# A change to a kernel

A Trainium2 kernel in raw Bass. Each change is traced through the code before it is run; then its result is given, and at the end why.

## The inputs

The reference program's inputs, by name, type and shape:

~~~text
x: float32 [128, 64, 128]
ctx_1024: float32 [128, 64, 128]
L0_xattn_Wk_w: float32 [128, 128]
L0_xattn_Wk_b: float32 [128]
L0_xattn_Wq_w: float32 [128, 128]
L0_xattn_Wq_b: float32 [128]
L0_xattn_Wv_w: float32 [128, 128]
L0_xattn_Wv_b: float32 [128]
L0_xattn_Wo_w: float32 [128, 128]
L0_xattn_Wo_b: float32 [128]
L0_ffn_qweights: int32 [6, 128, 128]
L0_ffn_scales: float32 [6, 128, 8]
L0_ffn_biases: float32 [6, 128]
L0_ffn_lora_a: float32 [6, 32, 128]
L0_ffn_lora_b: float32 [6, 128, 32]
L0_ffn_ln_gamma: float32 [3, 128]
L0_ffn_ln_beta: float32 [3, 128]
~~~

## The kernel

This version passes the check below. Parts that the changes do not touch are left out, as marked.

~~~python
from contextlib import ExitStack
import concourse.bass as bass
from concourse import mybir
F32 = mybir.dt.float32
F16 = mybir.dt.float16
BF16 = mybir.dt.bfloat16
I32 = mybir.dt.int32
ALU = mybir.AluOpType
ACT = mybir.ActivationFunctionType
AX_X = mybir.AxisListType.X
AX_XY = mybir.AxisListType.XY
BATCH, SEQ, D = 128, 64, 128
HEADS = 16
DH = D // HEADS
TOKENS = BATCH * SEQ
P = 128
TILE = P
CHUNK = 512
TPC = CHUNK // TILE
ADJ = 2
BANDS = HEADS // ADJ
NCHUNK = TOKENS // CHUNK
PPC = CHUNK // (2 * SEQ)
GROUPS = 4
SLOTS = HEADS // GROUPS
# ... lines 26 to 33 left out
STACK_DMAS = SLOTS + 2
ROW_BQ, ROW_BK, ROW_BV, ROW_BO = 0, 1, 2, 3
ROW_BL = 4
ROW_GAMMA = ROW_BL + NLIN
ROW_BETA = ROW_GAMMA + NBLK
# ... lines 39 to 45 stand in the diff
    ctx_t = ctx_in.rearrange("b s d -> (b s) d").rearrange("(c t p) d -> c p t d", t=TPC, p=P)
    out_t = out.rearrange("b s d -> (b s) d").rearrange("(c t p) d -> c p t d", t=TPC, p=P)
    x_pt = x.rearrange("b s d -> (b s) d").rearrange("(c t p) d -> p c t d", t=TPC, p=P)
    q_dram = nc.dram_tensor("q_parts", [NCHUNK, P, 2, 2 * CHUNK], F16, kind="Internal").ap()
    k_dram = nc.dram_tensor("k_parts", [NCHUNK, P, 2, CHUNK], F16, kind="Internal").ap()
    with ExitStack() as es:
# ... lines 52 to 57 left out
        ident = sb("ident", [P, P])
# ... lines 59 to 61 left out
        w_in = {k: sb("w_in_" + k, [P, P]) for k in "qkvo"}
# ... lines 63 to 70 left out
        wq_c = sb("wq_c", [P, P])
# ... lines 72 to 96 left out
        x_all = sb("x_all", [P, NCHUNK, TPC, D])
        ctx_sb = [sb(f"ctx_sb{i}", [P, TPC, D]) for i in range(2)]
# ... lines 99 to 113 left out
        att_t = [sb(f"att_t{i}", [P, 2, CHUNK // 2]) for i in range(2)]
# ... lines 115 to 125 left out
        wo_ps = ps("wo_ps", [P, CHUNK])
        work0 = ps("work0", [P, CHUNK])
        work1 = ps("work1", [P, CHUNK])
        bank = [score_ps[0][:, 0:CHUNK], score_ps[0][:, CHUNK:], score_ps[1][:, 0:CHUNK], score_ps[1][:, CHUNK:],
                att_ps[:, :], wo_ps[:, :], work0[:, :], work1[:, :]]
        s_wk_load = sem("s_wk_load")
# ... lines 132 to 138 left out
        s_wq = sem("s_wq")
# ... lines 140 to 144 left out
        s_tr = sem("s_tr")
        s_wready = sem("s_wready")
        s_pick = sem("s_pick")
        s_deq = sem("s_deq")
        s_lbt_ps = sem("s_lbt_ps")
        s_lbt = sem("s_lbt")
# ... lines 151 to 160 left out
        s_ctxin = [sem(f"s_ctxin{i}") for i in range(2)]
# ... lines 162 to 164 left out
        s_xln = sem("s_xln")
        s_xln_ps = sem("s_xln_ps")
# ... lines 167 to 175 left out
        h_xln, h_xln_ps, h_xln_t = sem("h_xln"), sem("h_xln_ps"), sem("h_xln_t")
        h_q_ps, h_q_hi, h_q_rest, h_q_lo = sem("h_q_ps"), sem("h_q_hi"), sem("h_q_rest"), sem("h_q_lo")
        h_stack, h_k_stack = sem("h_stack"), sem("h_k_stack")
# ... lines 179 to 182 left out
        s_wo = sem("s_wo")
# ... lines 184 to 204 left out
        def live(c):
            return not isinstance(c, int) or 0 <= c < NCHUNK
        def some(count):
            return not isinstance(count, int) or count > 0
        def band(head):
# ... lines 210 to 218 stand in the diff
            for c in range(2):
                body(c, c % 2, c // 2)
            with eng.Fori(1, 6) as i:
                body(2 * i, 0, i)
                body(2 * i + 1, 1, i)
            for c in range(12, NCHUNK + 2):
                body(c, c % 2, c // 2)
        def steps(eng, body):
            for t in range(FIRST_STEP, 8):
                body(t, t % 2)
            with eng.Fori(4, 7) as i:
                body(2 * i, 0)
                body(2 * i + 1, 1)
            for t in range(14, NCHUNK + STAGES - 1):
                body(t, t % 2)
        def layer_bank(i):
            return bank[4 + i // 4][:, P * (i % 4):P * (i % 4 + 1)]
        def half_columns(u):
            return slice(2 * TILE * u, 2 * TILE * (u + 1))
        def first_layer_bank(v, t, par):
            if v == 1 and isinstance(t, int) and t < FIRST_STEP:
                return bank[6 if t == 2 else 2]
            return bank[(5 if par else 2) if v == 1 else 3 - v]
# ... lines 242 to 245 left out
        def transpose_bank(v, t, par):
            if isinstance(t, int) and t < FIRST_STEP:
                return bank[3]
            return (None, bank[2 if par else 5], bank[4], bank[3])[v]
        def second_layer_bank(v, t):
            return bank[6] if isinstance(t, int) and t < FIRST_STEP else (None, bank[4], bank[3])[v]
        block = es.enter_context(nc.Block())
        @block.sync
        def _(sp):
            def store_q(k, par):
                sp.wait_ge(s_q_lo, k + 1)
                sp.dma_start(q_dram[k], parts[par][:, 0, :, :].rearrange("f l t -> f (l t)").unsqueeze(1)
                             .broadcast_to([P, 2, 2 * CHUNK])).then_inc(s_q_out, 16)
            def store_k(k, par):
                sp.wait_ge(s_k_lo, k + 1)
                sp.dma_start(k_dram[k], parts[par][:, 1, :, :]).then_inc(s_k_out, 16)
            def gather_q(k, par):
                sp.wait_ge(s_q_out, 16 * k)
                src = q_dram[k].rearrange("(g s j) a (l t) -> s (j a l) g t", g=GROUPS, s=SLOTS, l=2)
                for s in range(SLOTS):
                    r = ROWS_PER_SLOT * s
                    sp.dma_start(q_stack[par][r:r + ROWS_PER_SLOT, :, s % 2, :], src[s]).then_inc(s_stack[par], 16)
            def gather_k(k, par):
                sp.wait_ge(s_k_out, 16 * (k + 1))
                src = k_dram[k].rearrange("(g r) l t -> (r l) g t", g=GROUPS)
                for a in range(2):
                    sp.dma_start(k_stack[par][a:P:2, :, :], src).then_inc(s_stack[par], 16)
            def store_first_q(u, l, done):
                sp.wait_ge(done, 1)
                dst = q_dram[0].rearrange("f a (l t) -> f a l t", l=2)[:, :, l, half_columns(u)]
                src = parts[0][:, 0, l, half_columns(u)].unsqueeze(1).broadcast_to([P, 2, 2 * TILE])
                sp.dma_start(dst, src).then_inc(h_q_out[u], 16)
            def gather_first_q(u, stack):
                sp.wait_ge(h_q_out[u], 16 * 2)
                src = q_dram[0].rearrange("(g s j) a (l t) -> s (j a l) g t", g=GROUPS, s=SLOTS, l=2)
                for s in range(SLOTS):
                    r = ROWS_PER_SLOT * s
                    sp.dma_start(q_stack[0][r:r + ROWS_PER_SLOT, :, s % 2, half_columns(u)],
# ... lines 284 to 291 stand in the diff
                    sp.dma_start(w_in[k][:, :], src).then_inc(s_vo_load, 16)
                sp.dma_start(lb_in[:, :, :], lb.rearrange("l o r -> o l r")).then_inc(s_fload, 16)
                sp.dma_start(la_in[:, :, :], la.rearrange("l r d -> r l d")).then_inc(s_fload, 16)
                sp.dma_start(qw_in[:, :, :], qw.rearrange("l o d -> o l d")).then_inc(s_fload, 16)
                sp.dma_start(qs_in[:, :, :], qs.rearrange("l o s -> o l s")).then_inc(s_fload, 16)
                sp.dma_start(x_all[:, 2:4, :, :], x_pt[:, 2:4, :, :]).then_inc(s_xin[2], 16)
# ... lines 298 to 302 left out
                sp.wait_ge(s_const, 4)
                gather_first_q(0, h_stack)
                gather_first_q(1, s_stack[0])
                sp.wait_ge(s_ctx_ps, 1)
                sp.dma_start(ctx_sb[0][:, :, :], ctx_t[2]).then_inc(s_ctxin[0], 16)
                store_k(1, 1)
                store_q(1, 1)
                sp.wait_ge(s_ctx_ps, 2)
                sp.dma_start(ctx_sb[1][:, :, :], ctx_t[3]).then_inc(s_ctxin[1], 16)
                gather_k(1, 1)
                sp.wait_ge(s_const, 7)
                gather_q(1, 1)
            def chunk(c, par, half):
                if live(c + 2):
                    store_q(c + 2, par)
                if live(c + 4):
                    sp.wait_ge(s_ctx_ps, c + 3)
                    sp.dma_start(ctx_sb[par][:, :, :], ctx_t[c + 4]).then_inc(s_ctxin[par], 16)
                    sp.dma_start(x_all[:, c + 4, :, :], x_t[c + 4]).then_inc(s_xnext[par], 16)
                if live(c + 2):
                    sp.wait_ge(s_scores, PPC * (c + 1))
# ... lines 324 to 326 left out
            def step(t, par):
                k = t - 7
                if live(k):
                    sp.wait_ge(p_out, k + 1)
                    sp.dma_start(out_t[k], x_all[:, k, :, :]).then_inc(s_store, 16)
            prologue()
            chunks(sp, chunk)
            steps(sp, step)
            sp.wait_ge(s_store, 16 * NCHUNK)
        @block.gpsimd
        def _(pool):
            nc.gpsimd.memset(ident[:, :], 0.0).then_inc(s_const, 1)
            pool.wait_ge(s_const, 1)
            nc.gpsimd.affine_select(out=ident[:, :], in_=ident[:, :], compare_op=ALU.not_equal, fill=1.0, base=0,
# ... lines 341 to 346 left out
            def first_scale(k):
                pool.wait_ge(s_veps, k + 1)
                if some(k):
                    pool.wait_ge(s_xln, k)
                input_scale()
            def input_variance(k):
                pool.wait_ge(s_bn, k + 1)
                pool.wait_ge(s_xln, k)
# ... lines 355 to 367 left out
            def prologue():
                first_scale(0)
                pool.wait_ge(s_const, 2)
                nc.gpsimd.tensor_scalar(centre[:, :], ident[:, :], -1.0 / D, None, ALU.add).then_inc(s_const, 1)
# ... lines 372 to 377 left out
            def chunk(c, par, half):
                for p in range(PPC):
                    n = PPC * c + p
                    mc = c - (p == 0)
                    if live(mc):
                        m = n - 1
                        pool.wait_ge(s_rz, m + 1)
                        e = probs[(p - 1) % 4]
                        by_query = rz[(p - 1) % 4][:, :].unsqueeze(1).unsqueeze(3)
                        nc.gpsimd.tensor_tensor(e[:, :, :, :], e[:, :, :, :],
                                                by_query.broadcast_to([P, BANDS, SEQ, ADJ]),
# ... lines 389 to 395 stand in the diff
                                        ALU.pow).then_inc(p_rs[v], 1)
            def step(t, par):
                for v, k in ((3, t - 6), (2, t - 4)):
# ... lines 399 to 421 left out
            steps(pool, step)
        @block.vector
        def _(dve):
# ... lines 425 to 438 left out
            def centred_query_weights():
                dve.wait_ge(s_wq_load, 16)
                nc.vector.tensor_reduce(wq_sum[:, :], w_in["q"][:, :], AX_X, ALU.add).then_inc(s_wq, 1)
                dve.wait_ge(s_wq, 1)
                nc.vector.tensor_scalar(wq_mean[:, :], wq_sum[:, :], -2.0 / D, None, ALU.mult).then_inc(s_wq, 1)
                dve.wait_ge(s_wq, 2)
                nc.vector.tensor_scalar(wq_c[:, :], w_in["q"][:, :], 2.0, wq_mean[:, :], ALU.mult,
                                        ALU.add).then_inc(s_wq, 1)
            def identities():
                dve.wait_ge(s_const, 2)
                nc.vector.tensor_copy(ident_bf[:, :], ident[:, :]).then_inc(s_cast, 1)
                nc.vector.tensor_scalar(neg_ident[:, :], ident[:, :], -1.0, None, ALU.mult).then_inc(s_cast, 1)
            def pick_columns():
                dve.wait_ge(s_const, 2)
                nc.vector.tensor_tensor(pick_a[:, :], ident[:, 0:NROWS], ident[:, 32:32 + NROWS], ALU.add).then_inc(s_pick, 1)
# ... lines 454 to 456 left out
                nc.vector.tensor_tensor(pick[:, :], pick_a[:, :], ident[:, 64:64 + NROWS], ALU.add).then_inc(s_pick, 1)
# ... lines 458 to 460 left out
            def bias_columns():
                dve.wait_ge(s_row_load, 16 * 7)
                nc.vector.tensor_copy(rows_h[:, :].rearrange("p (h j) -> p h j", j=DH),
                                      rows[:, :].rearrange("p (j h) -> p h j", j=DH)).then_inc(s_wperm, 1)
# ... lines 465 to 480 left out
            def output_weights():
                dve.wait_ge(s_zero, 2)
                dve.wait_ge(s_vo_load, 16 * 2)
                wo_cols = w_in["o"][:, :].rearrange("p (j o u) -> p o u j", o=2, u=8)
# ... lines 485 to 494 left out
            def first_key_parts():
                dve.wait_ge(s_wready, 4)
# ... lines 497 to 512 left out
            def low_rank_rows():
                dve.wait_ge(s_lbt_ps, 2)
                nc.vector.tensor_copy(lb_t[:, 0:4, :].rearrange("r l p -> r (l p)"), bank[0][0:RANK, :])
                nc.vector.tensor_copy(lb_t[:, 4:NLIN, :].rearrange("r l p -> r (l p)"),
                                      bank[1][0:RANK, 0:2 * P]).then_inc(s_lbt, 1)
            def effective_weights():
                dve.wait_ge(s_deq, 2)
                dve.wait_ge(s_lora, 2)
                nc.vector.tensor_tensor(w_eff[:, 0:4, :], bank[4].rearrange("p (l d) -> p l d", d=D), w_deq[:, 0:4, :],
                                        ALU.add).then_inc(s_weff, 1)
                nc.vector.tensor_tensor(w_eff[:, 4:NLIN, :], bank[5][:, 0:2 * P].rearrange("p (l d) -> p l d", d=D),
                                        w_deq[:, 4:NLIN, :], ALU.add).then_inc(s_weff, 1)
                dve.wait_ge(s_weff, 1)
                nc.vector.tensor_reduce(fold[:, 0:1], w_eff[:, 0, :], AX_X, ALU.add).then_inc(s_fold, 1)
                dve.wait_ge(s_fold, 1)
                dve.wait_ge(s_wready, 4)
                nc.vector.tensor_tensor(fold[:, 1:2], cols[:, ROW_BL:ROW_BL + 1], fold[:, 0:1],
                                        ALU.subtract).then_inc(s_fold, 1)
                dve.wait_ge(s_fold, 2)
                nc.vector.tensor_scalar(fold[:, 2:3], fold[:, 1:2], 1.0 / D, None, ALU.mult).then_inc(s_fold, 1)
                dve.wait_ge(s_fold, 3)
                nc.vector.tensor_scalar(w_eff[:, 0, :], w_eff[:, 0, :], fold[:, 2:3], None,
                                        ALU.add).then_inc(s_weff, 1)
# ... lines 536 to 574 left out
                dve.wait_ge(p_mv[1], 2 * k + 2)
                nc.vector.scalar_tensor_tensor(ve2[1][:, lo:hi], ag[:, 1, :], 1.0 / D, ag[:, 3, :], ALU.mult,
                                               ALU.add).then_inc(p_st[1], 1)
            def prologue():
# ... lines 579 to 594 stand in the diff
                    if live(c):
                        dve.wait_ge(s_scores, n + 1)
                        if some(n - 1):
                            dve.wait_ge(s_shifted, n - 1)
# ... lines 599 to 601 left out
                    if p == 1 and live(c + 3):
                        if not isinstance(c, int) or c + 3 >= 4:
# ... lines 604 to 613 left out
                        dve.wait_ge(s_zsum, m + 1)
                        nc.vector.reciprocal(rz[(p - 1) % 4][:, :], zsum[q][:, :]).then_inc(s_rz, 1)
                    if p == 3 and live(c - 2):
                        dve.wait_ge(s_wo, c - 1)
# ... lines 618 to 626 stand in the diff
                return ins
            def layer_stats(v, lo, src):
                for i in range(TPC):
                    ins = nc.vector.bn_stats(st2[v][:, lo + i, :], src[:, TILE * i:TILE * (i + 1)])
                return ins
            def step(t, par):
                if isinstance(t, int) and t <= FIRST_STEP:
                    dve.wait_ge(s_x2, t + 1 if t < FIRST_STEP else NCHUNK)
                if live(t) and isinstance(t, int) and t <= FIRST_STEP:
# ... lines 636 to 638 left out
                if live(t - 6):
                    dve.wait_ge(p_y[3], t - 5)
                    layer_stats(3, 0, bank[0]).then_inc(p_bn[3], 1)
                    combine_layer(3, t - 6)
                if live(t - 4):
                    dve.wait_ge(p_y[2], t - 3)
                    layer_stats(2, 0, bank[1]).then_inc(p_bn[2], 1)
# ... lines 646 to 651 left out
                if not isinstance(t, int) or (t >= FIRST_STEP and live(t + 1)):
                    input_stats(t + 1)
                for v, k in ((2, t - 5), (3, t - 7), (1, t - 3)):
                    if v == 3 and live(k):
                        dve.wait_ge(p_c[3], k + 1)
                        nc.vector.tensor_tensor(x_all[:, k, :, :], by_token(bank[6]), x_all[:, k, :, :],
                                                ALU.add).then_inc(p_out, 1)
                    elif live(k):
# ... lines 660 to 667 left out
            steps(dve, step)
        @block.scalar
        def _(act):
            def transposed(k, source, count):
                act.wait_ge(s_tr, count)
                nc.scalar.activation(w_t[k][:, :].rearrange("p (h j) -> p h j", j=DH),
                                     source[:, 0:P].rearrange("p (j h) -> p h j", j=DH), ACT.Copy).then_inc(s_wready, 1)
            def transposed_layers():
                act.wait_ge(s_lint_ps, 1)
                nc.scalar.activation(lin_t[:, 0:4, :].rearrange("p l d -> p (l d)"), bank[4], ACT.Copy).then_inc(s_lint, 4)
                act.wait_ge(s_lint_ps, 2)
                nc.scalar.activation(lin_t[:, 4:NLIN, :].rearrange("p l d -> p (l d)"), bank[5][:, 0:2 * P],
                                     ACT.Copy).then_inc(s_lint, 2)
            def normalised_input(k):
                act.wait_ge(s_rstd, k + 1)
                if some(k):
                    act.wait_ge(s_xln_ps, k)
                for t in range(TPC):
                    ins = nc.scalar.activation(xln[:, t, :], x_all[:, k, t, :], ACT.Copy, scale=half_rstd[:, t:t + 1])
                ins.then_inc(s_xln, 1)
            def context_columns(k, par):
                act.wait_ge(s_ctx_ps, k + 1)
                if some(k - 1):
                    act.wait_ge(s_v_ps, k - 1)
                nc.scalar.activation(ctx_tr[par][:, :], work1[:, :], ACT.Copy).then_inc(s_ctx_t, 1)
            def input_columns(k):
                act.wait_ge(s_xln_ps, k + 1)
                if some(k):
                    act.wait_ge(s_q_ps, k)
                nc.scalar.activation(xln_t[:, :], work0[:, :], ACT.Copy).then_inc(s_xln_t, 1)
            def q_high(k, par):
                act.wait_ge(s_q_ps, k + 1)
                if isinstance(k, int) and k == 2:
                    for u in range(2):
                        act.wait_ge(h_q_out[u], 16 * 2)
                elif some(k - 2):
                    act.wait_ge(s_q_out, 16 * (k - 2))
                nc.scalar.activation(parts[par][:, 0, 0, :], work0[:, :], ACT.Identity,
                                     bias=cols_h[:, ROW_BQ:ROW_BQ + 1]).then_inc(s_q_hi, 1)
            def q_low(k, par):
                act.wait_ge(s_q_rest, k + 1)
                nc.scalar.activation(parts[par][:, 0, 1, :], work0[:, :], ACT.Identity,
                                     bias=cols_h[:, ROW_BQ:ROW_BQ + 1]).then_inc(s_q_lo, 1)
            def k_high(k, par):
                act.wait_ge(s_k_ps, k + 1)
                if some(k - 1):
                    act.wait_ge(s_k_out, 16 * (k - 1))
                nc.scalar.activation(parts[par][:, 1, 0, :], work1[:, :], ACT.Identity,
                                     bias=cols_h[:, ROW_BK:ROW_BK + 1]).then_inc(s_k_hi, 1)
            def k_low(k, par):
                act.wait_ge(s_k_rest, k + 1)
                nc.scalar.activation(parts[par][:, 1, 1, :], work1[:, :], ACT.Identity,
                                     bias=cols_h[:, ROW_BK:ROW_BK + 1]).then_inc(s_k_lo, 1)
            def value_blocks(k, par):
                for b in range(2):
                    dst = v_diag[par][SEQ * b:SEQ * (b + 1), :].rearrange("p (u a e) -> p u a e", a=4, e=16)
                    ins = nc.scalar.activation(
                        dst[:, :, 0:4:3, DH * b:DH * (b + 1)],
# ... lines 726 to 739 stand in the diff
                for t in (2 * u, 2 * u + 1):
                    ins = nc.scalar.activation(xln[:, t, :], x_all[:, 0, t, :], ACT.Copy, scale=half_rstd[:, t:t + 1])
                ins.then_inc(done, 1)
            def first_columns(u, src, ready, done):
                act.wait_ge(ready, 1)
                nc.scalar.activation(xln_t[:, half_columns(u)], src[:, half_columns(u)], ACT.Copy).then_inc(done, 1)
# ... lines 746 to 749 left out
            def gather_first_k():
                act.wait_ge(s_k_out, 16)
                src = k_dram[0].rearrange("(g r) l t -> (r l) g t", g=GROUPS)
                for a in range(2):
                    act.dma_start(k_stack[0][a:P:2, :, :], src).then_inc(h_k_stack, 16)
# ... lines 755 to 787 stand in the diff
                    n = PPC * c + p
                    act.wait_ge(s_shifted, n + 1)
                    if some(n - 3):
                        act.wait_ge(s_pv, n - 3)
# ... lines 792 to 796 left out
                if isinstance(c, int) and c == 0:
                    act.wait_ge(s_v_ps, 1)
                    act.wait_ge(s_vzero, 2)
                    value_blocks(0, 0)
# ... lines 801 to 815 stand in the diff
                        act.wait_ge(s_wo, c - 2)
                    nc.scalar.activation(att_t[1 - par][:, :, :].rearrange("p o t -> p (o t)"), att_ps[:, :],
                                         ACT.Copy).then_inc(s_att_t, 1)
                if live(c):
                    exponentials(2)
# ... lines 821 to 827 stand in the diff
                    normalised_input(c + 3)
                if live(c + 1):
                    act.wait_ge(s_v_ps, c + 2)
# ... lines 831 to 837 stand in the diff
                    act.wait_ge(p_zt[v], k)
                for t in range(TPC):
                    ins = nc.scalar.activation(z[v][0][:, t, :], src[:, TILE * t:TILE * (t + 1)], ACT.Copy,
                                               scale=rs2[v][:, lo + t:lo + t + 1])
                ins.then_inc(p_z[v], 1)
            def step(t, par):
# ... lines 844 to 853 left out
                if live(t - 6):
                    normalise(3, t - 6, 0, t - 5, bank[0])
                gelu(1, t - 3)
                if live(t - 5):
                    if live(t - 6):
                        act.wait_ge(p_z[3], t - 5)
                    nc.scalar.activation(by_token(bank[0]), seed_rows(3), ACT.Copy).then_inc(p_seed3, 1)
                if live(t - 4):
                    normalise(2, t - 4, 0, t - 3, bank[1])
                if live(t - 3):
                    if live(t - 4):
                        act.wait_ge(p_z[2], t - 3)
                    elif isinstance(t, int) and t == 3:
                        act.wait_ge(s_seed, 4)
                        act.wait_ge(s_exp, PPC * NCHUNK)
                    nc.scalar.activation(by_token(bank[1]), seed_rows(2), ACT.Copy).then_inc(p_seed2, 1)
                if live(t - 1):
# ... lines 871 to 874 left out
                    nc.scalar.activation(h[0][(par - 1) % 2][:, :], bank[7], ACT.Identity,
# ... lines 876 to 880 left out
            steps(act, step)
        @block.tensor
        def _(pe):
            def value_and_output_weights():
                pe.wait_ge(s_vo_load, 16 * 2)
                nc.tensor.transpose(bank[2][:, 0:P], w_in["v"][:, :], ident[:, :]).then_inc(s_tr, 1)
                pe.wait_ge(s_wperm, 5)
                for o in range(2):
                    for b in range(2):
                        ins = nc.tensor.transpose(bank[4][:, P * (2 * o + b):P * (2 * o + b + 1)],
                                                  wo_split[:, o, b, :], ident[:, :])
                ins.then_inc(s_tr, 1)
            def low_rank_columns():
                pe.wait_ge(s_fload, 16 * 4)
                for i in range(NLIN):
                    ins = nc.tensor.transpose(bank[i // 4][0:RANK, P * (i % 4):P * (i % 4 + 1)], lb_in[:, i, :],
                                              ident[:, :])
                ins.then_inc(s_lbt_ps, 2)
            def low_rank_products():
                pe.wait_ge(s_lbt, 1)
                pe.wait_ge(s_wready, 6)
                pe.wait_ge(h_q_lo, 1)
                for i in range(NLIN):
                    ins = nc.tensor.matmul(layer_bank(i), lb_t[:, i, :], la_in[:, i, :], start=True, stop=True)
                ins.then_inc(s_lora, 2)
            def transpose_layers():
                pe.wait_ge(s_weff, 3)
                pe.wait_ge(s_const, 5)
                for i in range(0, NLIN, 2):
                    nc.tensor.matmul(layer_bank(i), w_eff[:, i, :], centre[:, :], start=True, stop=True)
                    ins = nc.tensor.transpose(layer_bank(i + 1), w_eff[:, i + 1, :], ident[:, :])
                    if i > 0:
                        ins.then_inc(s_lint_ps, 1)
# ... lines 914 to 917 left out
            def first_layer_rows():
                pe.wait_ge(s_neg_last, 1)
                pe.wait_ge(s_lint, NLIN)
                for v in range(2):
                    ins = nc.tensor.matmul(att_ps[:, P * v:P * (v + 1)], pick_row[:, 3 + v, :], bias3[:, :], start=v == 0,
                                           stop=v == 0, skip_group_check=True)
                nc.tensor.matmul(att_ps[:, P:2 * P], neg_last[:, :], lin_t[:, 4, :], start=False, stop=True,
                                 skip_group_check=True).then_inc(s_seed_ps, 1)
            def project_out(t, att):
                b, u = t % 2, t // 2
                for o in range(2):
                    ins = nc.tensor.matmul(wo_ps[:, TILE * t:TILE * (t + 1)], att[:, o, TILE * u:TILE * (u + 1)],
                                           wo_t[:, o, b, :], start=False, stop=o == 1, skip_group_check=True)
                return ins
            def scores(mp, mb):
                for grp in range(GROUPS):
                    for b in range(2):
                        q0, k0 = query0(mp, b), TILE * mp + SEQ * b
                        for r in range(2):
                            half_rows = slice(64 * r, 64 * (r + 1))
                            c0 = CHUNK * r + 2 * SEQ * grp
                            ins = nc.tensor.matmul(
                                score_ps[mp % 2][SEQ * b:SEQ * (b + 1), c0:c0 + 2 * SEQ],
                                k_stack[mb][half_rows, grp, k0:k0 + SEQ],
                                q_stack[mb][half_rows, grp, :, q0:q0 + SEQ],
                                start=grp == 0, stop=False, skip_group_check=True,
                                tile_position=(64 * r, SEQ * b))
                ins.then_inc(s_scores, 1)
            def transpose_context(par):
                dst = work1[:, :].rearrange("p (u v b k) -> p u b v k", u=2, v=2, b=2)
                for t in range(TPC):
                    ins = nc.tensor.transpose(dst[:, t // 2, t % 2], ctx_sb[par][:, t, :], ident[:, :])
                ins.then_inc(s_ctx_ps, 1)
            def transpose_input():
                for t in range(TPC):
                    ins = nc.tensor.transpose(work0[:, TILE * t:TILE * (t + 1)], xln[:, t, :], ident[:, :])
                ins.then_inc(s_xln_ps, 1)
            def project_q(k):
                pe.wait_ge(s_xln_t, k + 1)
                nc.tensor.matmul(work0[:, :], w_t["q"][:, :], xln_t[:, :], start=True, stop=False,
                                 skip_group_check=True).then_inc(s_q_ps, 1)
            def project_k(k, par):
                pe.wait_ge(s_ctx_t, k + 1)
                nc.tensor.matmul(work1[:, :], w_t["k"][:, :], ctx_tr[par][:, :], start=True, stop=False,
                                 skip_group_check=True).then_inc(s_k_ps, 1)
            def project_v(par):
                bias_rows(work0[:, :], 0, head_major=True)
                for q in range(PPC):
                    ins = nc.tensor.matmul(work0[:, TILE * q:TILE * (q + 1)], ctx_tr[par][:, TILE * q:TILE * (q + 1)],
                                           w_t["v"][:, :], start=False, stop=True, skip_group_check=True)
                ins.then_inc(s_v_ps, 1)
            def q_remainder(k, par):
                pe.wait_ge(s_q_hi, k + 1)
                nc.tensor.matmul(work0[:, :], neg_ident[:, :], parts[par][:, 0, 0, :], start=False, stop=True,
# ... lines 972 to 976 left out
            def keep_awake(count):
                for i in range(count):
                    nc.tensor.matmul(bank[6][:, 0:P], ident[:, :], ident[:, :], start=True, stop=True)
            def first_transposes(u, dst, ready, done):
                pe.wait_ge(ready, 1)
                for t in (2 * u, 2 * u + 1):
                    ins = nc.tensor.transpose(dst[:, TILE * t:TILE * (t + 1)], xln[:, t, :], ident[:, :])
                ins.then_inc(done, 1)
            def first_q(u, dst, ready, done):
                pe.wait_ge(ready, 1)
                nc.tensor.matmul(dst[:, half_columns(u)], w_t["q"][:, :], xln_t[:, half_columns(u)], start=True,
                                 stop=False, skip_group_check=True).then_inc(done, 1)
# ... lines 989 to 991 left out
                                 stop=True, skip_group_check=True).then_inc(done, 1)
            def prologue():
                pe.wait_ge(s_const, 2)
# ... lines 995 to 1040 stand in the diff
                    mc, mp = (c, p + 1) if p < 3 else (c + 1, 0)
                    if live(mc):
                        m = n + 1
                        mb = par if p < 3 else 1 - par
# ... lines 1045 to 1047 left out
                        elif isinstance(m, int) and m == 2:
                            pe.wait_ge(s_stack[0], 16 * SLOTS)
# ... lines 1050 to 1052 left out
                        scores(mp, mb)
                    if live(c):
                        pe.wait_ge(s_negmax, n + 1)
                        for o in range(2):
                            ins = nc.tensor.matmul(score_ps[p % 2][:, CHUNK * o:CHUNK * (o + 1)], ident_bf[:, :],
# ... lines 1058 to 1065 stand in the diff
                        transpose_context(par)
                    if p == 1 and live(c + 2):
                        project_q(c + 2)
                    if p == 2 and live(c + 2):
                        project_k(c + 2, par)
                    if p == 3 and live(c + 1):
                        if live(c + 2):
                            pe.wait_ge(s_q_lo, c + 3)
# ... lines 1074 to 1086 stand in the diff
                    mc, mp = (c, p - 2) if p >= 2 else (c - 1, p + 2)
                    if live(mc):
                        m = n - 2
                        mb = par if p >= 2 else 1 - par
# ... lines 1091 to 1108 left out
                    if p == 0 and live(c + 2):
                        pe.wait_ge(s_xln, c + 3)
                        pe.wait_ge(s_v, c + 1)
                        transpose_input()
                    if p == 1 and live(c + 2):
# ... lines 1114 to 1120 stand in the diff
                    ins = nc.tensor.transpose(dst[:, TILE * t:TILE * (t + 1)], z[v][i][:, t, :], ident[:, :])
                ins.then_inc(p_zt[v], 1)
            def first_layer(v, hk, dst):
                for t in range(TPC):
# ... lines 1125 to 1128 left out
            def step(t, par):
                if isinstance(t, int):
                    if t == 1:
                        pe.wait_ge(s_k_lo, NCHUNK)
                    elif t == 2:
                        pe.wait_ge(s_v, NCHUNK)
                    elif t == 3:
                        pe.wait_ge(s_exp, PPC * NCHUNK)
                    elif t == FIRST_STEP:
                        pe.wait_ge(s_x2, NCHUNK)
                for v, k in ((3, t - 6), (2, t - 4), (1, t - 2)):
# ... lines 1140 to 1143 left out
                    if live(k):
# ... lines 1145 to 1147 left out
                        elif v == 2:
                            pe.wait_ge(p_seed2, k + 1)
                        elif isinstance(t, int) and t <= FIRST_STEP:
                            if some(k):
                                pe.wait_ge(p_z[1], k)
                        elif live(t - 4):
# ... lines 1154 to 1161 left out
                if live(t - 1):
                    if some(t - 1):
                        pe.wait_ge(p_h[0], t - 1)
                    transpose_z(0, t - 1, bank[7], 1 - par)
                if live(t - 7):
# ... lines 1167 to 1170 left out
                    for i in range(TPC):
                        nc.tensor.matmul(bank[6][:, TILE * i:TILE * (i + 1)],
                                         h[2][1 - par][:, TILE * i:TILE * (i + 1)], ident[:, :], is_transpose=True,
                                         start=i == 0, stop=False, skip_group_check=True)
                for v, k in ((2, t - 5), (3, t - 7), (1, t - 3)):
                    if live(k):
                        pe.wait_ge(p_g[v], k + 1)
                        if v == 3:
                            for i in range(TPC):
                                ins = nc.tensor.matmul(bank[6][:, TILE * i:TILE * (i + 1)],
# ... lines 1181 to 1190 left out
            steps(pe, step)
# ... lines 1192 to 1209 left out
~~~

## The check

Each version is built for the chip and then run in the instruction-level simulator with its race detector on. The run must end, and the outputs must be finite and agree with the reference within bounds. A version can fail by a data race, a semaphore race, a deadlock, NaN or inf, wrong values, a read of memory that it has not written, or a refusal by the build. The simulator fills memory that was never written with NaN and refuses most reads of bytes that still belong to an earlier tile. The race detector takes semaphore waits and drains, with what follows from them, as order. Queue order serves between TensorE's matmuls and transposes, except in the row-tile case below; on another engine it does not order a compute instruction's write after an earlier compute instruction's read, whatever the distance. It also counts as data races, when nothing orders them, two engines on one PSUM bank and 32-partition quadrant, reads included; two matmuls from different row tiles of one tiling mode into one bank and quadrant; and two Pool instructions in which different Q7 cores both read or both write the same 16 partitions, the cores being counted from each operand's start partition. A wait on an engine's compute instruction covers its earlier compute instructions. Most reads of SBUF or PSUM bytes last written under another tensor's name are refused, padding included.

## Change 1, to the kernel above

~~~diff
--- before.py
+++ after.py
@@ -39,7 +39,10 @@
 NROWS = ROW_BETA + NBLK
 BIAS_ROWS = [ROW_BV, ROW_BO, ROW_BL, ROW_BL + 2, ROW_BL + 4]
 STAGES = 8
-EARLY = {0: (12, 3), 1: (13, 3), 2: (15, 0), 3: (16, 0), 4: (16, 2)}
+EARLY = {"PE": {0: (12, 3), 1: (13, 3), 2: (15, 0), 4: (16, 2)},
+         "DVE": {0: (12, 3), 1: (13, 3), 2: (15, 1), 3: (16, 0), 4: (16, 3)},
+         "ACT": {0: (12, 3), 1: (13, 3), 2: (15, 2), 3: (15, 3), 4: (16, 2)},
+         "POOL": {0: (12, 3), 1: (13, 3), 2: (15, 1), 3: (16, 0), 4: (16, 2)}}
 FIRST_STEP = 5
 def build(nc, x, ctx_in, wk, bk, wq, bq, wv, bv, wo, bo, qw, qs, qb, la, lb, gamma, beta, out):
     x_t = x.rearrange("b s d -> (b s) d").rearrange("(c t p) d -> c p t d", t=TPC, p=P)
@@ -210,9 +213,9 @@
             return GROUPS * (head // 2 % 2) + head // SLOTS
         def query0(pair, b):
             return 256 * (pair // 2) + SEQ * (pair % 2) + TILE * b
-        def early_steps(c, p, step):
+        def early_steps(eng, c, p, step):
             if isinstance(c, int):
-                for t, place in EARLY.items():
+                for t, place in EARLY[eng].items():
                     if place == (c, p):
                         step(t, t % 2)
         def chunks(eng, body):
@@ -284,8 +287,9 @@
                                  src[s][:, :, half_columns(u)]).then_inc(stack, 16)
             def prologue():
                 sp.dma_start(x_all[:, 0, :, :], x_t[0]).then_inc(s_xin[0], 16)
+                sp.dma_start(w_in["k"][:, :], wk).then_inc(s_wk_load, 16)
+                sp.dma_start(ctx_sb[0][:, :, :], ctx_t[0]).then_inc(s_ctxin[0], 16)
                 sp.dma_start(w_in["q"][:, :], wq).then_inc(s_wq_load, 16)
-                sp.dma_start(ctx_sb[0][:, :, :], ctx_t[0]).then_inc(s_ctxin[0], 16)
                 sp.dma_start(x_all[:, 1, :, :], x_t[1]).then_inc(s_xin[1], 16)
                 sp.dma_start(ctx_sb[1][:, :, :], ctx_t[1]).then_inc(s_ctxin[1], 16)
                 for k, src in (("v", wv), ("o", wo)):
@@ -389,7 +393,7 @@
                                                 ALU.mult).then_inc(s_probs, 1)
                     if p == 1 and live(c + 3):
                         input_variance(c + 3)
-                    early_steps(c, p, step)
+                    early_steps("POOL", c, p, step)
             def norm_scales(v, lo, hi, count):
                 pool.wait_ge(p_st[v], count)
                 nc.gpsimd.tensor_tensor(rs2[v][:, lo:hi], ve2[v][:, lo:hi], minus_half[:, lo:hi],
@@ -579,16 +583,15 @@
                 pick_columns()
                 identities()
                 next_input(0)
+                centred_query_weights()
                 bias_columns()
-                centred_query_weights()
                 first_key_parts()
                 next_input(1)
                 output_weights()
                 bias_parts()
-                low_rank_rows()
                 dequantised_weights()
                 next_input(2)
-                effective_weights()
+                low_rank_rows()
             def chunk(c, par, half):
                 for p in range(PPC):
                     n = PPC * c + p
@@ -618,9 +621,11 @@
                         nc.vector.tensor_tensor(x_all[:, c - 2, :, :],
                                                 wo_ps[:, :].rearrange("p (t d) -> p t d", t=TPC),
                                                 x_all[:, c - 2, :, :], ALU.add).then_inc(s_x2, 1)
-                    if isinstance(c, int) and c == 0 and p == 1:
+                    if isinstance(c, int) and c == 0 and p == 0:
+                        effective_weights()
+                    if isinstance(c, int) and c == 0 and p == 2:
                         first_layer_seeds()
-                    early_steps(c, p, step)
+                    early_steps("DVE", c, p, step)
             def input_stats(k):
                 for i in range(TPC):
                     ins = nc.vector.bn_stats(st2[1][:, i, :], x_all[:, k, i, :])
@@ -726,14 +731,13 @@
                         work0[SEQ * b:SEQ * (b + 1), :].rearrange("p (u s j) -> p u s j", s=2, j=DH), ACT.Copy)
                 ins.then_inc(s_v, 1)
             def bias_loads():
-                act.dma_start(w_in["k"][:, :], wk).then_inc(s_wk_load, 16)
                 for r, src in ((ROW_BQ, bq), (ROW_BK, bk), (ROW_BV, bv), (ROW_BO, bo)):
                     act.dma_start(rows[r:r + 1, :], src.rearrange("(a n) -> a n", a=1)).then_inc(s_row_load, 16)
                 act.dma_start(rows[ROW_BL:ROW_BL + NLIN, :], qb).then_inc(s_row_load, 16)
                 act.dma_start(rows[ROW_GAMMA:ROW_GAMMA + NBLK, :], gamma).then_inc(s_row_load, 16)
                 act.dma_start(rows[ROW_BETA:ROW_BETA + NBLK, :], beta).then_inc(s_row_load, 16)
             def bias_columns():
-                act.wait_ge(s_tr, 2)
+                act.wait_ge(s_tr, 3)
                 nc.scalar.activation(cols[:, :], bank[3][:, 0:NROWS], ACT.Copy).then_inc(s_wready, 1)
                 nc.scalar.activation(cols_h[:, :], bank[3][:, NROWS:2 * NROWS], ACT.Copy).then_inc(s_wready, 1)
             def first_input(u, done):
@@ -755,33 +759,33 @@
             def prologue():
                 bias_loads()
                 transposed("k", bank[1], 1)
-                context_columns(0, 0)
-                bias_columns()
                 act.wait_ge(s_rstd, 1)
                 first_input(0, h_xln)
-                transposed("q", bank[0], 3)
+                context_columns(0, 0)
+                transposed("q", bank[0], 2)
+                first_columns(0, wo_ps, h_xln_ps, h_xln_t)
+                bias_columns()
+                first_input(1, s_xln)
                 act.wait_ge(s_wready, 4)
-                first_columns(0, wo_ps, h_xln_ps, h_xln_t)
-                first_input(1, s_xln)
                 first_q_part(0, 0, wo_ps, h_q_ps, h_q_hi)
                 first_q_part(0, 1, wo_ps, h_q_rest, h_q_lo)
                 first_columns(1, work0, s_xln_ps, s_xln_t)
                 first_q_part(1, 0, work0, s_q_ps, s_q_hi)
                 first_q_part(1, 1, work0, s_q_rest, s_q_lo)
+                normalised_input(1)
                 gather_first_k()
-                normalised_input(1)
                 context_columns(1, 1)
+                input_columns(1)
+                k_high(1, 1)
+                q_high(1, 1)
+                k_low(1, 1)
+                q_low(1, 1)
                 transposed("v", bank[2], 4)
                 act.wait_ge(s_tr, 5)
                 nc.scalar.activation(wo_t[:, :, :, :].rearrange("p o b n -> p (o b n)"), bank[4],
                                      ACT.Copy).then_inc(s_wready, 1)
-                k_high(1, 1)
-                input_columns(1)
-                k_low(1, 1)
                 nc.scalar.activation(neg_last[:, :], cols[:, ROW_BL + 5:ROW_BL + 6].broadcast_to([P, P]), ACT.Copy,
                                      scale=-1.0).then_inc(s_neg_last, 1)
-                q_high(1, 1)
-                q_low(1, 1)
                 normalised_input(2)
             def chunk(c, par, half):
                 def exponentials(p):
@@ -801,15 +805,15 @@
                 if live(c + 2):
                     context_columns(c + 2, par)
                     input_columns(c + 2)
-                if isinstance(c, int) and c == 0:
-                    transposed_layers()
-                early_steps(c, 0, step)
+                early_steps("ACT", c, 0, step)
                 if live(c):
                     exponentials(1)
                 if live(c + 2):
                     q_high(c + 2, par)
                     q_low(c + 2, par)
-                early_steps(c, 1, step)
+                if isinstance(c, int) and c == 0:
+                    transposed_layers()
+                early_steps("ACT", c, 1, step)
                 if live(c - 1):
                     act.wait_ge(s_pv, PPC * c)
                     if some(c - 2):
@@ -821,7 +825,7 @@
                 if live(c + 2):
                     k_high(c + 2, par)
                     k_low(c + 2, par)
-                early_steps(c, 2, step)
+                early_steps("ACT", c, 2, step)
                 if live(c):
                     exponentials(3)
                 if live(c + 3):
@@ -831,7 +835,7 @@
                     if live(c - 1):
                         act.wait_ge(s_pv, PPC * c)
                     value_blocks(c + 1, 1 - par)
-                early_steps(c, 3, step)
+                early_steps("ACT", c, 3, step)
             def normalise(v, k, lo, count, src):
                 act.wait_ge(p_rs[v], count)
                 if some(k):
@@ -995,46 +999,46 @@
                 keep_awake(6)
                 pe.wait_ge(s_wk_load, 16)
                 nc.tensor.transpose(bank[1][:, 0:P], w_in["k"][:, :], ident[:, :]).then_inc(s_tr, 1)
+                keep_awake(2)
                 pe.wait_ge(s_ctxin[0], 16)
                 transpose_context(0)
+                pe.wait_ge(s_wq, 3)
+                nc.tensor.transpose(bank[0][:, 0:P], wq_c[:, :], ident[:, :]).then_inc(s_tr, 1)
+                first_transposes(0, wo_ps, h_xln, h_xln_ps)
                 pe.wait_ge(s_wperm, 1)
                 nc.tensor.transpose(bank[3][:, 0:NROWS], rows[:, :], ident[0:NROWS, 0:NROWS])
                 nc.tensor.transpose(bank[3][:, NROWS:2 * NROWS], rows_h[:, :],
                                     ident[0:NROWS, 0:NROWS]).then_inc(s_tr, 1)
-                pe.wait_ge(s_wq, 3)
-                nc.tensor.transpose(bank[0][:, 0:P], wq_c[:, :], ident[:, :]).then_inc(s_tr, 1)
                 pe.wait_ge(s_wready, 1)
                 project_k(0, 0)
-                first_transposes(0, wo_ps, h_xln, h_xln_ps)
+                pe.wait_ge(s_wready, 2)
+                first_q(0, wo_ps, h_xln_t, h_q_ps)
+                first_transposes(1, work0, s_xln, s_xln_ps)
                 pe.wait_ge(s_cast, 2)
                 k_remainder(0, 0)
-                pe.wait_ge(s_wready, 4)
-                first_q(0, wo_ps, h_xln_t, h_q_ps)
-                first_transposes(1, work0, s_xln, s_xln_ps)
                 first_q_remainder(0, wo_ps, h_q_hi, h_q_rest)
                 first_q(1, work0, s_xln_t, s_q_ps)
                 pe.wait_ge(s_ctxin[1], 16)
                 pe.wait_ge(s_k_lo, 1)
                 transpose_context(1)
                 first_q_remainder(1, work0, s_q_hi, s_q_rest)
+                value_and_output_weights()
                 low_rank_columns()
-                value_and_output_weights()
-                project_k(1, 1)
                 pe.wait_ge(s_xln, 2)
                 pe.wait_ge(s_q_lo, 1)
                 transpose_input()
+                project_k(1, 1)
+                project_q(1)
                 k_remainder(1, 1)
-                project_q(1)
-                low_rank_products()
                 q_remainder(1, 1)
+                pe.wait_ge(h_k_stack, 16 * 2)
+                pe.wait_ge(h_stack, 16 * SLOTS)
+                scores(0, 0)
                 pe.wait_ge(s_pick, 2 + len(BIAS_ROWS))
                 pe.wait_ge(s_split, 7)
                 pe.wait_ge(s_q_lo, 2)
+                pe.wait_ge(s_wready, 5)
                 project_v(0)
-                pe.wait_ge(h_k_stack, 16 * 2)
-                pe.wait_ge(h_stack, 16 * SLOTS)
-                scores(0, 0)
-                transpose_layers()
             def chunk(c, par, half):
                 for p in range(PPC):
                     n = PPC * c + p
@@ -1058,8 +1062,13 @@
                                                    negmax[p % 2][:, :].unsqueeze(1).broadcast_to([P, 8, SEQ]),
                                                    start=False, stop=True, skip_group_check=True)
                         ins.then_inc(s_shifted, 1)
-                    if isinstance(c, int) and c == 0 and p == 1:
-                        first_layer_rows()
+                    if isinstance(c, int) and c == 0:
+                        if p == 0:
+                            low_rank_products()
+                        elif p == 1:
+                            transpose_layers()
+                        elif p == 2:
+                            first_layer_rows()
                     if p == 0 and live(c + 2):
                         pe.wait_ge(s_ctxin[par], 16 * (half + 2))
                         pe.wait_ge(s_k_lo, c + 2)
@@ -1074,13 +1083,20 @@
                         else:
                             pe.wait_ge(s_v, c + 1)
                         project_v(1 - par)
+                    if isinstance(c, int) and c == NCHUNK - 1 and p == 3:
+                        step(3, 1)
                     if p == 3 and live(c - 1):
                         pe.wait_ge(s_att_t, c)
                         if some(c - 1):
                             pe.wait_ge(s_x2, c - 1)
                         bias_rows(wo_ps[:, :], 1)
                         project_out(0, att_t[1 - par])
-                    if p < 3 and live(c - 2):
+                    if isinstance(c, int) and c == NCHUNK:
+                        if p == 0:
+                            for t in range(1, TPC):
+                                ins = project_out(t, att_t[par])
+                            ins.then_inc(s_wo, 1)
+                    elif p < 3 and live(c - 2):
                         ins = project_out(p + 1, att_t[par])
                         if p == 2:
                             ins.then_inc(s_wo, 1)
@@ -1114,7 +1130,7 @@
                         q_remainder(c + 2, par)
                     if p == 2 and live(c + 2):
                         k_remainder(c + 2, par)
-                    early_steps(c, p, step)
+                    early_steps("PE", c, p, step)
             def transpose_z(v, k, dst, i=0):
                 pe.wait_ge(p_z[v], k + 1)
                 for t in range(TPC):
~~~

### Trace

1. The diff, in order.
- EARLY: one placement table per engine. PE loses step 3, and `early_steps` takes an engine name.
- SP prologue: the wk load moves here from ACT, ahead of wq. `s_wk_load` and `s_wq_load` are touched.
- POOL: a table lookup.
- DVE prologue: `centred_query_weights` goes before `bias_columns`. `low_rank_rows` moves to the end (reads banks 0, 1; `s_lbt`). `effective_weights` moves to chunk 0 p 0, and `first_layer_seeds` to p 2.
- ACT: `bias_columns` waits `s_tr` 3. The prologue is reordered, and `transposed_layers` comes after `q_low(2)`.
- PE prologue: reordered. `scores(0, 0)` goes before `project_v(0)`. `low_rank_products`, `transpose_layers` and `first_layer_rows` go to chunk 0 p 0, 1, 2.
- PE tail: `step(3, 1)` at chunk 15 p 3, and `project_out` batched at c = 16 p 0.

2. `s_tr` numbering. PE now increments in the order k (1), q (2), rows (3), v (4), o (5). ACT waits 1 for k, 2 for q in `transposed("q", bank[0], 2)`, 3 in `bias_columns`, 4 for v, and 5 for wo. All five match.

3. `s_wready` numbering. ACT increments in the order k 1, q 2, cols 3, cols_h 4, v 5, wo_t 6. PE waits 1 before `project_k(0, 0)`, 2 before `first_q`, 5 before `project_v(0)`, and 6 in `low_rank_products`. ACT itself waits 4 before using `cols_h` in `first_q_part`. Each count covers its reader.

4. The wk load. `w_in["k"]` is still loaded once, with `s_wk_load` reaching 16, and PE waits 16 before its transpose. Only the issuing queue changes. Closed.

5. Bank reuse around `low_rank_columns`. It transposes six `lb_in` slices into `bank[i // 4][0:RANK, ...]`: slices 0 to 3 fill bank 0, columns 0 to 511, and slices 4 and 5 fill bank 1, columns 0 to 255. Earlier tenants are the q weights in bank 0 and the k weights in bank 1. PE has waited `s_wready` 2, which covers both ACT copies. The write into these banks is ordered.

6. Who reads those transposes? DVE does, in `low_rank_rows`: `dve.wait_ge(s_lbt_ps, 2)`, then `tensor_copy(... bank[0][0:RANK, :])` and `tensor_copy(... bank[1][0:RANK, 0:2 * P]).then_inc(s_lbt, 1)`. The call is now the last in the DVE prologue, after `dequantised_weights()` and `next_input(2)`.

7. Who overwrites those banks next? `bank = [score_ps[0][:, 0:CHUNK], score_ps[0][:, CHUNK:], ...]`, so banks 0 and 1 are `score_ps[0]`. `scores(0, 0)` writes `score_ps[mp % 2]` with mp = 0. For r = 0, c0 = 0, 128, 256, 384 covers bank 0; for r = 1, c0 = 512 to 896 covers bank 1. With b = 0 and 1, partitions 0 to 127 are written. This covers every byte of `bank[0][0:RANK, :]` and of the read part of bank 1.

8. Is there a wait on `s_lbt` between the two? In the old order `low_rank_products()` ran before `scores(0, 0)`, and its first line is `pe.wait_ge(s_lbt, 1)`. In the new order that call sits in chunk 0 p 0, after `scores(0, 0)`. The prologue's waits after `low_rank_columns` must therefore carry the order:
- `s_xln` 2 comes from ACT `normalised_input(1)`, which needs `s_rstd` 2. That stems from `next_input(1)` on DVE, several calls before `low_rank_rows`.
- `s_q_lo` 1 is ACT after `first_q_remainder(1)`.
- `project_k(1, 1)` needs `s_ctx_t` 2, and `project_q(1)` needs `s_xln_t` 2. Both are ACT work on PE output.
- `q_remainder(1, 1)` waits `s_q_hi` 2, from ACT. `k_remainder`'s body is partly left out, but its partner is ACT `k_high(1, 1)`, which waits `s_k_ps` and cols_h only.
- `h_k_stack` 32 comes from ACT's DMA after `s_k_out`. `h_stack` 64 (16 * SLOTS, with SLOTS = 4) comes from SP's gather after `h_q_out[0]` and `s_const` 4.

9. Could one of these imply the end of `low_rank_rows`? Its only increment is `s_lbt`, and the only printed wait on that is inside `low_rank_products`. A later DVE increment could stand in for it, but DVE's next work is chunk 0 p 0, which begins with `dve.wait_ge(s_scores, n + 1)`, that is `s_scores` 1, raised by `scores(0, 0)` itself. So no DVE instruction following `low_rank_rows` can be known finished before that matmul group. The suspicion does not close.

10. Consequence. PE writes banks 0 and 1 while the DVE copies may be pending or running: an unordered write after read on the same bytes. The Trainium skill's PSUM page says that TensorE writing and VectorE reading one bank × 32-partition quadrant at once collides, and that PSUM should be guarded by bank and quadrant with semaphores. DVE also has `dequantised_weights` and `next_input(2)` ahead of the copy, so it may even read scores instead of the transposes. The values would then be wrong too, but the access is already a race.

11. Deferred weights in chunk 0. PE p 0 waits `s_negmax` 1, shifts, then runs `low_rank_products`. DVE p 0 gives negmax before `effective_weights` waits `s_lora` 2. PE p 1 `transpose_layers` waits `s_weff` 3 from that. ACT reaches `transposed_layers` after `q_low(2)`, whose remainder PE issues at p 1. `first_layer_rows` at p 2 waits `s_lint` 6. No cycle appears. The guard between `first_layer_seeds` and the first attention write to `att_ps` lies in left-out lines 1091 to 1108.

12. Tail. PE runs step 3 exactly once, at chunk 15 p 3. At c = 16 p 0, `project_out` 1 to 3 follow `project_out(0)` from chunk 15 p 3's `live(c - 1)` for context 14, on `att_t[par]`, and `s_wo` gets one increment. At c = 17, contexts are served by p 0 to 2 as before. The counts agree.

13. Weighing. The semaphore numbering, the loads and the tail hold on the printed lines. The missing `s_lbt` order between DVE's `low_rank_rows` and PE's `scores(0, 0)` exists on every schedule and occurs before chunk 0. The forecast is a data race on `score_ps[0]`; wrong values would be only a second effect.

Verdict before the run: it fails with a data race (chance of passing: 4 in 100).

### Result

The version failed with a data race.

~~~text
PsumBankConflict: PSUM bank conflict (core 0): PE WRITE(score_ps0) and the earlier DVE READ(score_ps0) both use PSUM bank 0, partitions 0-31, and nothing orders them: the earlier instruction is DVE instruction #55 and engine PE is only synchronized with DVE instructions through #37.
Prior Instruction I-863 : DVE TensorCopy wait:S[s_lbt_ps]>=2 out=[dt.float32@lb_t_set:[[768, 32], [1, 512]]] in=[dt.float32@score_ps0_set:[[1024, 32], [1, 512]]] 
Current Instruction I-2928 :  PE Matmult wait:S[h_stack]>=64 out=[dt.float32@score_ps0_set:[[1024, 64], [1, 128]]] in=[dt.float16@q_stack0_set:[[4096, 64], [512, 2], [1, 64]], dt.float16@k_stack0_set:[[2048, 64], [1, 64]]] start_tensor_calc=True stop_tensor_calc=False tile_size=(64, 64) tile_position=(0, 0) 
~~~

## Trying a fix

Steps 7 to 10 already found this fault. The earlier DVE TensorCopy I-863, instruction #55, reads `score_ps0` in `low_rank_rows`; the PE Matmult I-2928, waiting `h_stack` 64, is in `scores(0, 0)`. PE is synchronized only through DVE #37. PE needs `s_lbt` 1 before its first score write.

~~~diff
--- before.py
+++ after.py
@@ -1034,4 +1034,5 @@
                 pe.wait_ge(h_k_stack, 16 * 2)
                 pe.wait_ge(h_stack, 16 * SLOTS)
+                pe.wait_ge(s_lbt, 1)
                 scores(0, 0)
                 pe.wait_ge(s_pick, 2 + len(BIAS_ROWS))
~~~

The increment of `s_lbt` sits on the second copy, and a wait on it covers the first, so both banks are released before the scores. `low_rank_columns` raises `s_lbt_ps` earlier in PE order, so the new wait closes no printed cycle. It does make the scores follow `dequantised_weights` and `next_input(2)`, whose waits are left out. A hidden race on `att_ps` around the deferred seeds, or in the moved tail steps, remains the larger risk. Chance of passing: 85 in 100.

The patched version passed the check.

The run confirms that `pe.wait_ge(s_lbt, 1)` orders both DVE copies before `scores(0, 0)`, and that the att_ps and tail risks named in the forecast gave no fault in the simulator; the patched version was not run on a chip. The patch cures the fault. It gives up the overlap of these first scores with `dequantised_weights()` and `next_input(2)`. The later wait in `low_rank_products()` is now redundant on PE.

## Why change 1 failed

The deciding rule is in the check: an engine pair on one PSUM bank and quadrant needs an order, reads included. Before the change, the wait at the head of `low_rank_products()` gave it, because that call stood ahead of the first scores.

A chip is exposed too. The PSUM page says that such a write during a VectorE read raises `PSUM_COLLISION` and gives wrong reads. A late copy would take scores into `lb_t`. How often that timing occurs was not measured.

The trace in hindsight. The forecast was right, by the real cause. Steps 8 and 9 decided it, and the run bears them out.

One detail of step 8 is loose: `k_high(1, 1)` itself waits only for `s_k_ps`. The wait for `cols_h` is `act.wait_ge(s_wready, 4)`, earlier in ACT's prologue. Neither wait implies the DVE copies.

Step 11 left the guard on `att_ps` open, because it lies in left-out lines; `k_remainder`, which step 8 calls partly left out, is not printed at all. The patched version keeps the deferred weights and the tail of steps 11 and 12 unchanged, so the simulator met no fault there. That settles nothing about the chip.

To carry over. When a call containing a semaphore wait is moved behind another write on its engine, check whether that wait also protected the bytes or PSUM bank that the write reuses. Here the wait on `s_lbt` for `lb_t` also guarded `score_ps[0]`.
